# A change to a kernel

A Trainium2 kernel in raw Bass. Each change is traced through the code before it is run; then its result is given, and at the end why.

## The inputs

From the reference program:

~~~python
kernel_name = 'mk_xattn_ffn_d1_seqx_r4_ac5f2b'
~~~

The reference program's inputs, by name, type and shape:

~~~text
x: float32 [128, 128, 256]
ctx_1024: float32 [128, 128, 256]
L0_xattn_Wq: float32 [256, 256]
L0_xattn_bq: float32 [256]
L0_xattn_Wkv: float32 [256, 512]
L0_xattn_bkv: float32 [512]
L0_xattn_Wo: float32 [256, 256]
L0_xattn_bo: float32 [256]
L0_ffn_w_router: float32 [256]
L0_ffn_w_block: float32 [256, 256]
~~~

## The kernel

This version passes the check below.

~~~python
import math
from contextlib import ExitStack
import concourse.bass as bass
from concourse import mybir
def cross_attention_routed_ffn(
    nc: bass.Bass,
    x: bass.AP,
    ctx_in: bass.AP,
    w_q: bass.AP,
    b_q: bass.AP,
    w_kv: bass.AP,
    b_kv: bass.AP,
    w_o: bass.AP,
    b_o: bass.AP,
    w_router: bass.AP,
    w_block: bass.AP,
    out: bass.AP,
):
    f32 = mybir.dt.float32
    f32r = mybir.dt.float32r
    ALU = mybir.AluOpType
    ACT = mybir.ActivationFunctionType
    AX = mybir.AxisListType
    B, T, E = x.shape
    H = 16
    D = E // H
    P = 128
    C = E // P
    J = 4
    KEEP = int(T * 0.75)
    DROP = T - KEEP
    EPS = 1e-5
    LOWEST = -3.4028234663852886e38
    SCALE = 1.0 / D ** 0.5
    assert T == P and E == C * P and B % 16 == 0 and DROP % 8 == 0
    GROUP = 8
    R = 16
    CUBIC = 0.044715
    SLOPE = (2.0 / math.pi) ** 0.5
    ZW = E + 2
    ctx = ExitStack()
    with ctx:
        def sb(name, shape, dt=f32):
            return ctx.enter_context(nc.sbuf_tensor(name, shape, dt))
        def sem(name):
            return ctx.enter_context(nc.semaphore(name))
        x_sb = sb("x_sb", [P, R, E])
        c_sb = sb("c_sb", [P, 8, E])
        xhat = sb("xhat", [P, 4, E])
        t_hi = sb("t_hi", [P, 4, 2, C, 2 * T], f32r)
        t_lo = sb("t_lo", [P, 4, 2, C, 2 * T], f32r)
        q_raw = sb("q_raw", [P, 2, C, 2, T])
        q_eo = sb("q_eo", [P, 2, 2, C, 2, T])
        k_sb = sb("k_sb", [P, 2, C, 2 * T])
        v_sb = sb("v_sb", [P, 2, E])
        v_pad = sb("v_pad", [P, 2, H // 2, 3, D])
        e_sb = sb("e_sb", [P, 4, J, C, 2, T])
        o_sb = sb("o_sb", [P, 2, E])
        x1_sb = sb("x1_sb", [P, R, E])
        xt_sb = sb("xt_sb", [P, 2, E])
        z_sb = sb("z_sb", [P, R, ZW])
        g_sb = sb("g_sb", [P, 4, E])
        w_hi = {n: sb(f"w_{n}_hi", [P, C, E], f32r) for n in "qkv"}
        w_lo = {n: sb(f"w_{n}_lo", [P, C, E], f32r) for n in "qkv"}
        w_o_sb = sb("w_o_sb", [P, C, E])
        w_z_sb = sb("w_z_sb", [P, C, ZW])
        bq_sb = sb("bq_sb", [P, C])
        bk_sb = sb("bk_sb", [P, C])
        bv_sb = sb("bv_sb", [P, E])
        bo_sb = sb("bo_sb", [P, E])
        ident = sb("ident", [P, P])
        minus_mean = sb("minus_mean", [P, P])
        eps_sb = sb("eps_sb", [P, 2])
        minus_half = sb("minus_half", [P, 2])
        st1 = sb("st1", [P, 4, 6])
        mv1 = sb("mv1", [P, R, 2])
        neg_m1 = sb("neg_m1", [P, R])
        ve1 = sb("ve1", [P, R])
        rstd1 = sb("rstd1", [P, R])
        st2 = sb("st2", [P, 4, 6])
        mv2 = sb("mv2", [P, R, 2])
        ve2 = sb("ve2", [P, R])
        rstd2 = sb("rstd2", [P, R])
        neg_max = sb("neg_max", [P, 4, H])
        sums = sb("sums", [P, 4, H])
        recip = sb("recip", [P, 4, H])
        cand = sb("cand", [GROUP, T])
        top8 = sb("top8", [GROUP, 8])
        keep_row = sb("keep_row", [GROUP, T])
        half_keep = sb("half_keep", [P, 2, GROUP])
        drop_rstd = sb("drop_rstd", [P, 2, GROUP])
        alpha = sb("alpha", [P, 2, GROUP])
        beta = sb("beta", [P, 2, GROUP])
        raw = z_sb[:, :, :].rearrange("p b e -> p (b e)")
        raw_w, at = {}, 0
        for n in "qkv":
            raw_w[n] = raw[:, at:at + C * E].rearrange("p (c e) -> p c e", c=C)
            at += C * E
        ps_s = ctx.enter_context(nc.psum_tensor("ps_s", [P, J + 1, C, 2, T], f32))
        ps_t = ctx.enter_context(nc.psum_tensor("ps_t", [P, 512], f32))
        ps_a = ctx.enter_context(nc.psum_tensor("ps_a", [P, 512], f32))
        ps_q = ctx.enter_context(nc.psum_tensor("ps_q", [P, 512], f32))
        ps_attn, ps_v, ps_proj = ps_a[:, 0:E], ps_a[:, E:2 * E], ps_a[:, E:2 * E]
        ps_xt = ps_q[:, 0:E]
        ps_z = ps_t[:, 0:ZW]
        ps_fifth = ps_s[:, J, :, :, :].rearrange("p c q t -> p (c q t)")
        ps_cand, ps_keep, ps_mean = ps_fifth[0:GROUP, 0:T], ps_fifth[:, T:T + GROUP], ps_a[:, 0:ZW]
        def bank(b, j):
            return J if j == 0 and b % 2 == 1 else j
        def inputs_bank(b):
            return ps_a if b == 1 else ps_t
        def has(b):
            return 0 <= b < B
        def upto(b):
            return min(b + 1, B)
        def pair(b):
            return b % R // 2
        def landed(b):
            return b // R * 16 + 16
        x_in = [sem(f"x_in{i}") for i in range(8)]
        c_in = [sem(f"c_in{i}") for i in range(8)]
        stored = [sem(f"stored{i}") for i in range(8)]
        w_in = {n: sem(f"w_{n}_in") for n in "qkvoz"}
        qk_bias_in, vo_bias_in = sem("qk_bias_in"), sem("vo_bias_in")
        const_ready = sem("const_ready")
        mask_step = sem("mask_step")
        v_pad_zero = sem("v_pad_zero")
        bq_scaled = sem("bq_scaled")
        w_hi_ready = {n: sem(f"w_{n}_hi_ready") for n in "qkv"}
        w_lo_ready = {n: sem(f"w_{n}_lo_ready") for n in "qkv"}
        w_mean_mm, w_z_ready = sem("w_mean_mm"), sem("w_z_ready")
        st1_ready, mv1_ready, ve1_ready, rstd1_ready = sem("st1_r"), sem("mv1_r"), sem("ve1_r"), sem("rstd1_r")
        st2_ready, mv2_ready, ve2_ready, rstd2_ready = sem("st2_r"), sem("mv2_r"), sem("ve2_r"), sem("rstd2_r")
        xhat_ready = sem("xhat_ready")
        xb_ready = sem("xb_ready")
        t_mm = sem("t_mm")
        t_hi_ready = sem("t_hi_ready")
        t_lo_ready = sem("t_lo_ready")
        q_mm = sem("q_mm")
        q_raw_ready = sem("q_raw_ready")
        q_eo_zero = sem("q_eo_zero")
        q_eo_in = [sem(f"q_eo_in{i}") for i in range(2)]
        k_mm = sem("k_mm")
        k_ready = sem("k_ready")
        s_mm = [sem(f"s_mm{j}") for j in range(J)]
        max_ready = [sem(f"max_ready{j}") for j in range(J)]
        exp_ready = [sem(f"exp_ready{j}") for j in range(J)]
        recip_ready = sem("recip_ready")
        v_mm = sem("v_mm")
        v_ready = sem("v_ready")
        v_pad_ready = sem("v_pad_ready")
        a_mm = sem("a_mm")
        o_ready = sem("o_ready")
        o_mm = sem("o_mm")
        x1_ready = sem("x1_ready")
        xt_mm = sem("xt_mm")
        xt_ready = sem("xt_ready")
        z_mm = sem("z_mm")
        z_ready = sem("z_ready")
        square_ready = sem("square_ready")
        factor_ready = sem("factor_ready")
        cubic_ready = sem("cubic_ready")
        tanh_ready = sem("tanh_ready")
        gelu_ready, gelu_sum_ready = sem("gelu_ready"), sem("gelu_sum_ready")
        score_mm = sem("score_mm")
        cand_ready = sem("cand_ready")
        top_found = sem("top_found")
        top_dropped = sem("top_dropped")
        keep_row_ready = sem("keep_row_ready")
        keep_mm = sem("keep_mm")
        keep_col_ready = sem("keep_col_ready")
        beta_ready = sem("beta_ready")
        u_ready, u_act_ready = sem("u_ready"), sem("u_act_ready")
        square_act_ready, gelu_dve_ready = sem("square_act_ready"), sem("gelu_dve_ready")
        final_ready = sem("final_ready")
        block = ctx.enter_context(nc.Block())
        U_ON_ACT = tuple(range(B - 13, B - 8)) + tuple(range(B - 5, B))
        SQUARE_ON_ACT, GELU_ON_DVE = B - 5, B - 7
        def u_on_act(b):
            return sum(1 for n in U_ON_ACT if n <= b)
        @block.sync
        def _(sp):
            def load_x(b):
                if b % 2 == 0 and has(b):
                    if has(b - R):
                        sp.wait_ge(x1_ready, upto(b + 1 - R))
                    sp.dma_start(x_sb[:, b % R:b % R + 2, :],
                                 x[b:b + 2, :, :].rearrange("b t e -> t b e")).then_inc(x_in[pair(b)], 16)
            def load_c(b):
                if b % 2 == 0 and has(b):
                    if has(b - 8):
                        sp.wait_ge(t_mm, upto(b - 7))
                    sp.dma_start(c_sb[:, b % 8:b % 8 + 2, :],
                                 ctx_in[b:b + 2, :, :].rearrange("b t e -> t b e")).then_inc(c_in[pair(b)], 16)
            def store(b):
                if b % 2 == 0 and has(b):
                    sp.wait_ge(final_ready, upto(b + 1))
                    sp.dma_start(out[b:b + 2, :, :].rearrange("b t e -> t b e"),
                                 z_sb[:, b % R:b % R + 2, 0:E]).then_inc(stored[pair(b)], 16)
            def queries_even_odd(b):
                if b % 2 == 0 and has(b):
                    n = (b // 2) % 2
                    if b == 0:
                        sp.wait_ge(q_eo_zero, 1)
                    sp.wait_ge(q_raw_ready, upto(b + 1))
                    if has(b - 4):
                        sp.wait_ge(s_mm[J - 1], upto(b - 3))
                    for par in range(2):
                        for j in range(J):
                            rows = slice(32 * j + D * par, 32 * j + D * par + D)
                            sp.dma_start(q_eo[rows, n, par, :, :, :], q_raw[rows, n, :, :, :]).then_inc(q_eo_in[n], 16)
            load_x(0)
            sp.dma_start(raw_w["q"], w_q.rearrange("(c p) e -> p c e", p=P)).then_inc(w_in["q"], 16)
            load_c(0)
            sp.dma_start(raw_w["k"], w_kv[:, 0:E].rearrange("(c p) e -> p c e", p=P)).then_inc(w_in["k"], 16)
            load_x(2)
            with nc.allow_non_contiguous_dma(reason="vectors of 256 elements, once"):
                sp.dma_start(bq_sb[:, :], b_q.rearrange("(c p) -> p c", p=P)).then_inc(qk_bias_in, 16)
                sp.dma_start(bk_sb[:, :], b_kv[0:E].rearrange("(c p) -> p c", p=P)).then_inc(qk_bias_in, 16)
            load_c(2)
            load_x(4)
            sp.dma_start(raw_w["v"], w_kv[:, E:2 * E].rearrange("(c p) e -> p c e", p=P)).then_inc(w_in["v"], 16)
            load_c(4)
            load_x(6)
            sp.dma_start(w_z_sb[:, :, 0:E], w_block.rearrange("(c p) e -> p c e", p=P)).then_inc(w_in["z"], 16)
            with nc.allow_non_contiguous_dma(reason="a vector of 256 elements, once"):
                sp.dma_start(w_z_sb[:, :, E:E + 1], w_router.rearrange("(c p a) -> p c a", p=P, a=1)).then_inc(w_in["z"], 16)
            sp.dma_start(bv_sb[:, :], b_kv[E:2 * E].rearrange("(a e) -> a e", a=1).to_broadcast([P, E])).then_inc(vo_bias_in, 16)
            sp.dma_start(bo_sb[:, :], b_o.rearrange("(a e) -> a e", a=1).to_broadcast([P, E])).then_inc(vo_bias_in, 16)
            queries_even_odd(0)
            load_x(8)
            sp.dma_start(w_o_sb[:, :, :], w_o.rearrange("(c p) e -> p c e", p=P)).then_inc(w_in["o"], 16)
            load_c(6)
            load_x(10)
            load_x(12)
            queries_even_odd(2)
            for s in range(0, B + 18):
                queries_even_odd(s + 3)
                load_c(s + 8)
                store(s - 17)
                load_x(s + 13)
            for n in range(8):
                sp.wait_ge(stored[n], B)
        @block.tensor
        def _(pe):
            pe.wait_ge(const_ready, 1)
            for n in range(20):
                nc.tensor.transpose(ps_s[:, 0, 0, n % 2, :], ident[:, :], ident[:, :])
            def three_terms(dst, lhs, rhs):
                terms = [(a, b) for a, b in ((0, 0), (1, 0), (0, 1))]
                for c in range(C):
                    for n, (a, b) in enumerate(terms):
                        last = nc.tensor.matmul(dst, lhs(a, c), rhs(b, c), start=(c == 0 and n == 0),
                                                stop=(c == C - 1 and n == len(terms) - 1))
                return last
            def full_terms(dst, lhs, rhs):
                for c in range(C):
                    last = nc.tensor.matmul(dst, lhs(c), rhs(c), start=(c == 0), stop=(c == C - 1))
                return last
            def mean_of_block_weights():
                pe.wait_ge(w_in["z"], 32)
                pe.wait_ge(t_lo_ready, upto(1))
                full_terms(ps_mean, lambda c: minus_mean[:, :], lambda c: w_z_sb[:, c, :]).then_inc(w_mean_mm, 1)
            def scores(b):
                if not has(b):
                    return
                r2, h = (b // 2) % 2, b % 2
                if h == 0:
                    pe.wait_ge(q_eo_in[r2], (b // 4 + 1) * 128)
                    pe.wait_ge(k_ready, upto(b + 1))
                if has(b - 1):
                    pe.wait_ge(exp_ready[3], upto(b - 1))
                    pe.wait_ge(exp_ready[1], upto(b - 1))
                    pe.wait_ge(exp_ready[2], upto(b - 1))
                if has(b - 2):
                    pe.wait_ge(exp_ready[0], upto(b - 2))
                if b % GROUP == 5 and has(b - 13):
                    pe.wait_ge(cand_ready, upto(b - 13 + 7))
                if b % GROUP == 1 and has(b - 17):
                    pe.wait_ge(keep_col_ready, upto(b - 17 + 7))
                for c in range(C):
                    for j in range(J):
                        rows = slice(32 * j, 32 * j + 32)
                        mm = nc.tensor.matmul(ps_s[:, bank(b, j), c, :, :], k_sb[rows, r2, c, h * T:(h + 1) * T],
                                              q_eo[rows, r2, :, c, h, :], start=True, stop=True)
                        if c == C - 1:
                            mm.then_inc(s_mm[j], 1)
            def transpose_inputs(b):
                if not has(b):
                    return
                pe.wait_ge(xhat_ready, upto(b))
                if b % 2 == 0:
                    pe.wait_ge(c_in[pair(b)], landed(b))
                if has(b - 10):
                    pe.wait_ge(z_ready, upto(b - 10))
                elif b == 2:
                    pe.wait_ge(t_lo_ready, upto(0))
                elif b > 2:
                    pe.wait_ge(t_lo_ready, upto(b - 1))
                for kind in range(2):
                    for c in range(C):
                        src = (xhat[:, b % 4, c * P:(c + 1) * P] if kind == 0
                               else c_sb[:, b % 8, c * P:(c + 1) * P])
                        n = kind * C + c
                        mm = nc.tensor.transpose(inputs_bank(b)[:, n * T:(n + 1) * T], src, ident[:, :])
                mm.then_inc(t_mm, 1)
            def transpose_x1(b):
                if not has(b):
                    return
                pe.wait_ge(x1_ready, upto(b))
                if b % 2 == 1:
                    pe.wait_ge(k_ready, upto(b + 5))
                else:
                    pe.wait_ge(q_raw_ready, upto(b + 6))
                if not has(b + 6):
                    pe.wait_ge(xt_ready, upto(b - 1))
                for c in range(C):
                    mm = nc.tensor.transpose(ps_xt[:, c * T:(c + 1) * T], x1_sb[:, b % R, c * P:(c + 1) * P], ident[:, :])
                mm.then_inc(xt_mm, 1)
            def attention(b):
                if not has(b):
                    return
                pe.wait_ge(v_pad_ready, upto(b))
                if b == B - 2:
                    pe.wait_ge(v_ready, upto(b + 1))
                elif has(b - 1):
                    pe.wait_ge(x1_ready, upto(b - 1))
                for c in range(C):
                    for par in range(2):
                        for j in range(J):
                            mm = nc.tensor.matmul(ps_attn[32 * j:32 * j + 32, c * T:(c + 1) * T],
                                                  v_pad[:, b % 2, c * J + j, par:par + 2, :].rearrange("p a d -> p (a d)"),
                                                  e_sb[:, b % 4, j, c, par, :],
                                                  start=(par == 0), stop=(par == 1))
                mm.then_inc(a_mm, 1)
            def values(b):
                if not has(b):
                    return
                if b == 0:
                    pe.wait_ge(w_lo_ready["v"], 1)
                    pe.wait_ge(w_z_ready, 1)
                if b == B - 1:
                    pe.wait_ge(x1_ready, upto(b - 2))
                elif has(b - 1):
                    pe.wait_ge(o_ready, upto(b - 1))
                n, h = (b // 2) % 4, b % 2
                three_terms(ps_v,
                            lambda a, c: (t_hi, t_lo)[a][:, n, 1, c, h * T:(h + 1) * T],
                            lambda a, c: (w_hi, w_lo)[a]["v"][:, c, :]).then_inc(v_mm, 1)
            def block_product(b):
                if not has(b):
                    return
                pe.wait_ge(xt_ready, upto(b))
                pe.wait_ge(t_lo_ready, upto(b + 9))
                if has(b - 1) and not has(b + 9):
                    pe.wait_ge(z_ready, upto(b - 1))
                full_terms(ps_z,
                           lambda c: xt_sb[:, b % 2, c * T:(c + 1) * T],
                           lambda c: w_z_sb[:, c, :]).then_inc(z_mm, 1)
            def queries_or_keys(b, kind):
                if b % 2 or not has(b):
                    return
                w = "qk"[kind]
                if kind == 0:
                    pe.wait_ge(t_lo_ready, upto(b + 1))
                    if has(b - 7):
                        pe.wait_ge(xt_ready, upto(b - 7))
                    elif has(b - 2):
                        pe.wait_ge(k_ready, upto(b - 1))
                else:
                    pe.wait_ge(t_lo_ready, upto(b + 1))
                    if has(b - 6):
                        pe.wait_ge(xt_ready, upto(b - 6))
                    else:
                        pe.wait_ge(q_raw_ready, upto(b + 1))
                if b == 0:
                    pe.wait_ge(w_lo_ready[w], 1)
                for m in range(C):
                    mm = three_terms(ps_q[:, m * 2 * T:(m + 1) * 2 * T],
                                     lambda a, c: (w_hi, w_lo)[a][w][:, c, m * P:(m + 1) * P],
                                     lambda a, c: (t_hi, t_lo)[a][:, (b // 2) % 4, kind, c, :])
                mm.then_inc((q_mm, k_mm)[kind], 2)
            def projection(b):
                if not has(b):
                    return
                pe.wait_ge(o_ready, upto(b))
                pe.wait_ge(v_ready, upto(b + 1))
                if b == 0:
                    pe.wait_ge(w_in["o"], 16)
                full_terms(ps_proj,
                           lambda c: o_sb[:, b % 2, c * T:(c + 1) * T],
                           lambda c: w_o_sb[:, c, :]).then_inc(o_mm, 1)
            def candidates(b):
                if b % GROUP == 0 and has(b):
                    pe.wait_ge(z_ready, upto(b + 7))
                    pe.wait_ge(exp_ready[0], upto(b + 11))
                    r = b % R
                    nc.tensor.transpose(ps_cand, z_sb[:, r:r + GROUP, E], ident[:, :]).then_inc(score_mm, 8)
            def keep_columns(b):
                if b % GROUP == 0 and has(b):
                    pe.wait_ge(keep_row_ready, upto(b + 7))
                    pe.wait_ge(exp_ready[0], upto(b + 15))
                    nc.tensor.transpose(ps_keep, keep_row[:, :], ident[0:GROUP, 0:GROUP]).then_inc(keep_mm, 8)
            transpose_inputs(0)
            transpose_inputs(1)
            queries_or_keys(0, 0)
            transpose_inputs(2)
            queries_or_keys(0, 1)
            transpose_inputs(3)
            scores(0)
            transpose_inputs(4)
            queries_or_keys(2, 0)
            mean_of_block_weights()
            transpose_inputs(5)
            scores(1)
            transpose_inputs(6)
            queries_or_keys(2, 1)
            values(0)
            queries_or_keys(4, 0)
            attention(0)
            for s in range(2, B - 1):
                scores(s)
                transpose_inputs(s + 5)
                values(s - 1)
                queries_or_keys(s + 2, 1)
                queries_or_keys(s + 3, 0)
                keep_columns(s - 16)
                candidates(s - 12)
                projection(s - 2)
                block_product(s - 4)
                transpose_x1(s - 3)
                attention(s - 1)
            scores(B - 1)
            values(B - 2)
            projection(B - 3)
            block_product(B - 5)
            transpose_x1(B - 4)
            values(B - 1)
            attention(B - 2)
            keep_columns(B - 16)
            transpose_x1(B - 3)
            block_product(B - 4)
            projection(B - 2)
            attention(B - 1)
            transpose_x1(B - 2)
            projection(B - 1)
            block_product(B - 3)
            transpose_x1(B - 1)
            block_product(B - 2)
            block_product(B - 1)
            candidates(B - 8)
            keep_columns(B - 8)
        @block.scalar
        def _(act):
            def weights_high(n):
                act.wait_ge(w_in[n], 16)
                nc.scalar.activation(w_hi[n][:, :, :], raw_w[n], ACT.Copy,
                                     scale=SCALE if n == "q" else 1.0).then_inc(w_hi_ready[n], 1)
            def exps(b, j):
                if not has(b):
                    return
                act.wait_ge(max_ready[j], upto(b))
                if j == 3 and has(b - 4):
                    act.wait_ge(a_mm, upto(b - 4))
                for c in range(C):
                    for par in range(2):
                        h = c * 2 * J + 2 * j + par
                        last = nc.scalar.activation(e_sb[:, b % 4, j, c, par, :], ps_s[:, bank(b, j), c, par, :], ACT.Exp,
                                                    bias=neg_max[:, b % 4, h:h + 1],
                                                    accum_out=sums[:, b % 4, h:h + 1])
                last.then_inc(exp_ready[j], 1)
            def inputs_high(b):
                if has(b):
                    act.wait_ge(t_mm, upto(b))
                    if has(b - 8):
                        act.wait_ge(v_mm, upto(b - 8))
                    n, h = (b // 2) % 4, b % 2
                    nc.scalar.copy(t_hi[:, n, :, :, h * T:(h + 1) * T].rearrange("p k c t -> p (k c) t"),
                                   inputs_bank(b)[:, :].rearrange("p (n t) -> p n t", t=T)).then_inc(t_hi_ready, 1)
            def attention_copy(b):
                if has(b):
                    act.wait_ge(a_mm, upto(b))
                    if has(b - 2):
                        act.wait_ge(o_mm, upto(b - 2))
                    nc.scalar.copy(o_sb[:, b % 2, :], ps_attn).then_inc(o_ready, 1)
            def gelu_square(b):
                act.wait_ge(z_ready, upto(b))
                if b - 4 < GELU_ON_DVE:
                    act.wait_ge(gelu_ready, upto(b - 4))
                else:
                    act.wait_ge(gelu_dve_ready, b - 4 - GELU_ON_DVE + 1)
                nc.scalar.activation(g_sb[:, b % 4, :], z_sb[:, b % R, 0:E], ACT.Square).then_inc(square_act_ready, 1)
            def unprocessed(b):
                g, k, r = (b // GROUP) % 2, b % GROUP, b % R
                act.wait_ge(beta_ready, upto(b))
                act.wait_ge(xt_mm, upto(b))
                nc.scalar.activation(x1_sb[:, r, :], x1_sb[:, r, :], ACT.Identity, bias=beta[:, g, k:k + 1],
                                     scale=alpha[:, g, k:k + 1]).then_inc(u_act_ready, 1)
            def gelu_tanh(b):
                if has(b):
                    act.wait_ge(cubic_ready, upto(b))
                    nc.scalar.activation(g_sb[:, b % 4, :], g_sb[:, b % 4, :], ACT.Tanh, scale=SLOPE).then_inc(tanh_ready, 1)
            weights_high("q")
            weights_high("k")
            inputs_high(0)
            inputs_high(1)
            inputs_high(2)
            weights_high("v")
            inputs_high(3)
            exps(0, 3)
            inputs_high(4)
            exps(0, 2)
            inputs_high(5)
            exps(0, 1)
            exps(0, 0)
            exps(1, 3)
            inputs_high(6)
            exps(1, 2)
            exps(1, 1)
            exps(1, 0)
            for s in range(2, B):
                attention_copy(s - 2)
                gelu_tanh(s - 7)
                inputs_high(s + 5)
                exps(s, 3)
                exps(s, 2)
                exps(s, 1)
                exps(s, 0)
            attention_copy(B - 2)
            gelu_square(B - 5)
            gelu_tanh(B - 7)
            gelu_square(B - 4)
            attention_copy(B - 1)
            gelu_tanh(B - 6)
            for b in range(B - 13, B - 8):
                unprocessed(b)
            gelu_tanh(B - 5)
            gelu_square(B - 3)
            gelu_tanh(B - 4)
            gelu_square(B - 2)
            gelu_tanh(B - 3)
            gelu_square(B - 1)
            gelu_tanh(B - 2)
            gelu_tanh(B - 1)
            for b in range(B - 5, B):
                unprocessed(b)
        @block.vector
        def _(dve):
            nc.vector.memset(v_pad[:, :, :, :, :], 0.0).then_inc(v_pad_zero, 1)
            def weights_low(n):
                dve.wait_ge(w_hi_ready[n], 1)
                nc.vector.scalar_tensor_tensor(w_lo[n][:, :, :], raw_w[n], SCALE if n == "q" else 1.0,
                                               w_hi[n][:, :, :].bitcast(f32), ALU.mult,
                                               ALU.subtract).then_inc(w_lo_ready[n], 1)
            def centre_block_weights():
                dve.wait_ge(w_mean_mm, 1)
                for c in range(C):
                    last = nc.vector.tensor_tensor(w_z_sb[:, c, :], w_z_sb[:, c, :], ps_mean, ALU.add)
                last.then_inc(w_z_ready, 1)
            def maxima(b, j):
                if not has(b):
                    return
                dve.wait_ge(s_mm[j], upto(b))
                nc.vector.tensor_reduce(neg_max[:, b % 4, :].rearrange("p (c j q) -> p j c q", c=C, j=J)[:, j, :, :],
                                        ps_s[:, bank(b, j), :, :, :], AX.X, ALU.max, negate=True).then_inc(max_ready[j], 1)
            def x1_transposed(b):
                if has(b):
                    dve.wait_ge(xt_mm, upto(b))
                    if has(b - 2):
                        dve.wait_ge(z_mm, upto(b - 2))
                    nc.vector.tensor_copy(xt_sb[:, b % 2, :], ps_xt).then_inc(xt_ready, 1)
            def residual(b):
                if has(b):
                    dve.wait_ge(o_mm, upto(b))
                    dve.wait_ge(xb_ready, upto(b))
                    nc.vector.tensor_tensor(x1_sb[:, b % R, :], ps_proj, x_sb[:, b % R, :],
                                            ALU.add).then_inc(x1_ready, 1)
            def stats2(b):
                if has(b):
                    dve.wait_ge(x1_ready, upto(b))
                    nc.vector.bn_stats(st2[:, b % 4, :], x1_sb[:, b % R, :]).then_inc(st2_ready, 1)
            def aggregate2(b):
                if has(b):
                    dve.wait_ge(st2_ready, upto(b))
                    nc.vector.bn_aggr(mv2[:, b % R, :], st2[:, b % 4, :]).then_inc(mv2_ready, 1)
            def stats1(b):
                if has(b):
                    if b % 2 == 0:
                        dve.wait_ge(x_in[pair(b)], landed(b))
                    nc.vector.bn_stats(st1[:, b % 4, :], x_sb[:, b % R, :]).then_inc(st1_ready, 1)
            def aggregate1(b):
                if has(b):
                    dve.wait_ge(st1_ready, upto(b))
                    nc.vector.bn_aggr(mv1[:, b % R, :], st1[:, b % 4, :]).then_inc(mv1_ready, 1)
            def inverse_sums(b):
                if has(b):
                    dve.wait_ge(exp_ready[0], upto(b))
                    nc.vector.reciprocal(recip[:, b % 4, :], sums[:, b % 4, :]).then_inc(recip_ready, 1)
            def inputs_low(b):
                if has(b):
                    n, h = (b // 2) % 4, b % 2
                    dve.wait_ge(t_hi_ready, upto(b))
                    part = (slice(None), n, slice(None), slice(None), slice(h * T, (h + 1) * T))
                    nc.vector.tensor_tensor(t_lo[part].rearrange("p k c t -> p (k c) t"),
                                            inputs_bank(b)[:, :].rearrange("p (n t) -> p n t", t=T),
                                            t_hi[part].rearrange("p k c t -> p (k c) t").bitcast(f32),
                                            ALU.subtract).then_inc(t_lo_ready, 1)
            def queries(b):
                if b % 2 == 0 and has(b):
                    dve.wait_ge(q_mm, upto(b + 1))
                    if has(b - 4):
                        dve.wait_ge(q_eo_in[(b // 2) % 2], b // 4 * 128)
                    if b == 0:
                        dve.wait_ge(qk_bias_in, 32)
                        nc.vector.tensor_scalar(bq_sb[:, :], bq_sb[:, :], SCALE, None, ALU.mult).then_inc(bq_scaled, 1)
                        dve.wait_ge(bq_scaled, 1)
                    nc.vector.tensor_tensor(q_raw[:, (b // 2) % 2, :, :, :].rearrange("p c b t -> p c (b t)"),
                                            ps_q[:, :].rearrange("p (c t) -> p c t", c=C),
                                            bq_sb[:, :].rearrange("p (c a) -> p c a", a=1).to_broadcast([P, C, 2 * T]),
                                            ALU.add).then_inc(q_raw_ready, 2)
            def keys(b):
                if b % 2 == 0 and has(b):
                    dve.wait_ge(k_mm, upto(b + 1))
                    if has(b - 4):
                        dve.wait_ge(s_mm[J - 1], upto(b - 3))
                    if b == 0:
                        dve.wait_ge(qk_bias_in, 32)
                    nc.vector.tensor_tensor(k_sb[:, (b // 2) % 2, :, :],
                                            ps_q[:, :].rearrange("p (c t) -> p c t", c=C),
                                            bk_sb[:, :].rearrange("p (c a) -> p c a", a=1).to_broadcast([P, C, 2 * T]),
                                            ALU.add).then_inc(k_ready, 2)
            def values_and_bias(b):
                if has(b):
                    dve.wait_ge(v_mm, upto(b))
                    if b == 0:
                        dve.wait_ge(vo_bias_in, 32)
                    if has(b - 2):
                        dve.wait_ge(v_pad_ready, upto(b - 2))
                    nc.vector.tensor_tensor(v_sb[:, b % 2, :], ps_v, bv_sb[:, :], ALU.add).then_inc(v_ready, 1)
            def product_scaled(b):
                if has(b):
                    dve.wait_ge(z_mm, upto(b))
                    dve.wait_ge(rstd2_ready, upto(b))
                    if b % 2 == 0 and has(b - R):
                        dve.wait_ge(stored[pair(b)], landed(b - R))
                    if b == 0:
                        dve.wait_ge(w_lo_ready["v"], 1)
                    nc.vector.tensor_scalar(z_sb[:, b % R, :], ps_z, rstd2[:, b % R:b % R + 1], None,
                                            ALU.mult).then_inc(z_ready, 1)
            def gelu_product(b):
                dve.wait_ge(tanh_ready, upto(b))
                nc.vector.scalar_tensor_tensor(z_sb[:, b % R, 0:E], g_sb[:, b % 4, :], 1.0, z_sb[:, b % R, 0:E],
                                               ALU.add, ALU.mult).then_inc(gelu_dve_ready, 1)
            def router(b, step):
                if b % GROUP or not has(b):
                    return
                if step == 0:
                    dve.wait_ge(score_mm, upto(b + 7))
                    nc.vector.tensor_scalar(cand[:, :], ps_cand[:, ::-1], -1.0, None, ALU.mult).then_inc(cand_ready, 8)
                elif step <= 8:
                    rnd, replace = divmod(step - 1, 2)
                    if replace:
                        dve.wait_ge(top_found, b + 2 * rnd + 2)
                        nc.vector.match_replace(cand[:, :], top8[:, :], cand[:, :], LOWEST).then_inc(top_dropped, 2)
                    else:
                        if rnd == 0:
                            dve.wait_ge(cand_ready, b + 8)
                        else:
                            dve.wait_ge(top_dropped, b + 2 * rnd)
                        nc.vector.max(top8[:, :], cand[:, :]).then_inc(top_found, 2)
                elif step == 9:
                    dve.wait_ge(top_dropped, b + 8)
                    if has(b - 1):
                        dve.wait_ge(keep_mm, b)
                    nc.vector.tensor_scalar(keep_row[:, ::-1], cand[:, :], LOWEST, None, ALU.is_gt).then_inc(keep_row_ready, 8)
                elif step == 10:
                    dve.wait_ge(keep_mm, b + 8)
                    dve.wait_ge(rstd2_ready, b + 8)
                    g, r = (b // GROUP) % 2, b % R
                    nc.vector.scalar_tensor_tensor(drop_rstd[:, g, :], ps_keep, -1.0, rstd2[:, r:r + GROUP], ALU.add, ALU.mult)
                    nc.vector.tensor_scalar(half_keep[:, g, :], ps_keep, 0.5, None, ALU.mult).then_inc(keep_col_ready, 8)
            def final(b):
                if has(b):
                    if b in U_ON_ACT:
                        dve.wait_ge(u_act_ready, u_on_act(b))
                    else:
                        dve.wait_ge(u_ready, b + 1 - u_on_act(b))
                    if b < GELU_ON_DVE:
                        dve.wait_ge(gelu_ready, upto(b))
                    else:
                        dve.wait_ge(gelu_dve_ready, b - GELU_ON_DVE + 1)
                    k, r = b % GROUP, b % R
                    nc.vector.scalar_tensor_tensor(z_sb[:, r, 0:E], z_sb[:, r, 0:E], half_keep[:, (b // GROUP) % 2, k:k + 1],
                                                   x1_sb[:, r, :], ALU.mult, ALU.add).then_inc(final_ready, 1)
            for b in range(2):
                stats1(b)
                aggregate1(b)
            weights_low("q")
            for b in range(2, 4):
                stats1(b)
                aggregate1(b)
            weights_low("k")
            inputs_low(0)
            inputs_low(1)
            for b in range(4, 6):
                stats1(b)
                aggregate1(b)
            queries(0)
            inputs_low(2)
            keys(0)
            weights_low("v")
            inputs_low(3)
            maxima(0, 3)
            maxima(0, 2)
            maxima(0, 1)
            maxima(0, 0)
            inputs_low(4)
            queries(2)
            for b in range(6, 8):
                stats1(b)
                aggregate1(b)
            inputs_low(5)
            centre_block_weights()
            maxima(1, 3)
            maxima(1, 2)
            maxima(1, 1)
            maxima(1, 0)
            inverse_sums(0)
            inputs_low(6)
            keys(2)
            values_and_bias(0)
            for b in range(8, 10):
                stats1(b)
                aggregate1(b)
            queries(4)
            for s in range(2, B):
                x1_transposed(s - 4)
                if s >= 4:
                    stats1(s + 10)
                aggregate2(s - 3)
                router(s - 15, 6)
                if s >= 4:
                    aggregate1(s + 10)
                maxima(s, 3)
                maxima(s, 2)
                inputs_low(s + 5)
                values_and_bias(s - 1)
                inverse_sums(s - 1)
                maxima(s, 1)
                queries(s + 3)
                router(s - 16, 10)
                router(s - 14, 5)
                router(s - 15, 7)
                router(s - 13, 2)
                router(s - 12, 0)
                keys(s + 2)
                residual(s - 2)
                maxima(s, 0)
                if s == B - 1:
                    values_and_bias(B - 1)
                router(s - 12, 1)
                router(s - 13, 3)
                final(s - 16)
                stats2(s - 2)
                router(s - 15, 8)
                product_scaled(s - 4)
                router(s - 13, 4)
                router(s - 15, 9)
                if s < 4:
                    for b in range(2 * s + 6, 2 * s + 8):
                        stats1(b)
                        aggregate1(b)
            x1_transposed(B - 4)
            aggregate2(B - 3)
            inverse_sums(B - 1)
            router(B - 16, 10)
            x1_transposed(B - 3)
            product_scaled(B - 4)
            gelu_product(B - 7)
            residual(B - 2)
            stats2(B - 2)
            aggregate2(B - 2)
            final(B - 16)
            final(B - 15)
            x1_transposed(B - 2)
            gelu_product(B - 6)
            residual(B - 1)
            stats2(B - 1)
            aggregate2(B - 1)
            product_scaled(B - 3)
            x1_transposed(B - 1)
            final(B - 14)
            gelu_product(B - 5)
            product_scaled(B - 2)
            final(B - 13)
            final(B - 12)
            gelu_product(B - 4)
            product_scaled(B - 1)
            final(B - 11)
            for step in range(9):
                router(B - 8, step)
            router(B - 8, 9)
            gelu_product(B - 3)
            router(B - 8, 10)
            gelu_product(B - 2)
            gelu_product(B - 1)
            final(B - 10)
            final(B - 9)
            for b in range(B - 8, B):
                final(b)
        @block.gpsimd
        def _(pool):
            nc.gpsimd.memset(ident[:, :], 0.0).then_inc(mask_step, 1)
            nc.gpsimd.memset(eps_sb[:, :], EPS).then_inc(mask_step, 1)
            nc.gpsimd.memset(minus_half[:, :], -0.5).then_inc(mask_step, 1)
            nc.gpsimd.memset(w_z_sb[:, :, E + 1:E + 2], 0.0).then_inc(mask_step, 1)
            nc.gpsimd.memset(minus_mean[:, :], -1.0 / E).then_inc(mask_step, 1)
            pool.wait_ge(mask_step, 5)
            nc.gpsimd.affine_select(out=ident[:, :], in_=ident[:, :], compare_op=ALU.not_equal, fill=1.0, base=0,
                                    pattern=[[-1, P]], channel_multiplier=1).then_inc(const_ready, 1)
            nc.gpsimd.memset(q_eo[:, :, :, :, :, :], 0.0).then_inc(q_eo_zero, 1)
            pool.wait_ge(v_pad_zero, 1)
            def rstd1_of_pair(b):
                if b % 2 == 0 and has(b):
                    r = slice(b % R, b % R + 2)
                    pool.wait_ge(mv1_ready, upto(b + 1))
                    nc.gpsimd.tensor_tensor(ve1[:, r], mv1[:, r, 1], eps_sb[:, :], ALU.add).then_inc(ve1_ready, 2)
                    nc.gpsimd.tensor_scalar(neg_m1[:, r], mv1[:, r, 0], -1.0, None, ALU.mult)
                    pool.wait_ge(ve1_ready, upto(b + 1))
                    nc.gpsimd.tensor_tensor(rstd1[:, r], ve1[:, r], minus_half[:, :], ALU.pow).then_inc(rstd1_ready, 2)
            def normalise(b):
                if has(b):
                    r = b % R
                    pool.wait_ge(rstd1_ready, upto(b))
                    if has(b - 4):
                        pool.wait_ge(t_mm, upto(b - 4))
                    nc.gpsimd.tensor_scalar(xhat[:, b % 4, :], x_sb[:, r, :], neg_m1[:, r:r + 1], rstd1[:, r:r + 1],
                                            ALU.add, ALU.mult).then_inc(xhat_ready, 1)
            def input_and_bias(b):
                if has(b):
                    pool.wait_ge(xhat_ready, upto(b))
                    if b == 0:
                        pool.wait_ge(vo_bias_in, 32)
                    nc.gpsimd.tensor_tensor(x_sb[:, b % R, :], x_sb[:, b % R, :], bo_sb[:, :],
                                            ALU.add).then_inc(xb_ready, 1)
            def values_over_sums(b):
                if has(b):
                    pool.wait_ge(recip_ready, upto(b))
                    pool.wait_ge(v_ready, upto(b))
                    if has(b - 2):
                        pool.wait_ge(a_mm, upto(b - 2))
                    nc.gpsimd.tensor_tensor(v_pad[:, b % 2, :, 0:3:2, :],
                                            v_sb[:, b % 2, :].rearrange("p (g q d) -> p g q d", q=2, d=D),
                                            recip[:, b % 4, :].rearrange("p (g q a) -> p g q a", q=2, a=1)
                                            .to_broadcast([P, H // 2, 2, D]),
                                            ALU.mult).then_inc(v_pad_ready, 1)
            def rstd2_of_pair(b):
                if b % 2 == 0 and has(b):
                    r = slice(b % R, b % R + 2)
                    pool.wait_ge(mv2_ready, upto(b + 1))
                    nc.gpsimd.tensor_tensor(ve2[:, r], mv2[:, r, 1], eps_sb[:, :], ALU.add).then_inc(ve2_ready, 2)
                    pool.wait_ge(ve2_ready, upto(b + 1))
                    nc.gpsimd.tensor_tensor(rstd2[:, r], ve2[:, r], minus_half[:, :], ALU.pow).then_inc(rstd2_ready, 2)
            def rstd2_of_one(b):
                pool.wait_ge(mv2_ready, upto(b))
                nc.gpsimd.tensor_tensor(ve2[:, b % R:b % R + 1], mv2[:, b % R:b % R + 1, 1], eps_sb[:, 0:1], ALU.add).then_inc(ve2_ready, 1)
                pool.wait_ge(ve2_ready, upto(b))
                nc.gpsimd.tensor_tensor(rstd2[:, b % R:b % R + 1], ve2[:, b % R:b % R + 1], minus_half[:, 0:1],
                                        ALU.pow).then_inc(rstd2_ready, 1)
            def gelu_square(b):
                if has(b):
                    pool.wait_ge(z_ready, upto(b))
                    if has(b - 4):
                        pool.wait_ge(gelu_ready, upto(b - 4))
                    nc.gpsimd.tensor_tensor(g_sb[:, b % 4, :], z_sb[:, b % R, 0:E], z_sb[:, b % R, 0:E],
                                            ALU.mult).then_inc(square_ready, 1)
            def gelu_factor(b):
                if has(b):
                    if b < SQUARE_ON_ACT:
                        pool.wait_ge(square_ready, upto(b))
                    else:
                        pool.wait_ge(square_act_ready, b - SQUARE_ON_ACT + 1)
                    nc.gpsimd.tensor_scalar(g_sb[:, b % 4, :], g_sb[:, b % 4, :], CUBIC, 1.0,
                                            ALU.mult, ALU.add).then_inc(factor_ready, 1)
            def gelu_cubic(b):
                if has(b):
                    pool.wait_ge(factor_ready, upto(b))
                    nc.gpsimd.tensor_tensor(g_sb[:, b % 4, :], g_sb[:, b % 4, :], z_sb[:, b % R, 0:E],
                                            ALU.mult).then_inc(cubic_ready, 1)
            def gelu_sum(b):
                if has(b):
                    pool.wait_ge(tanh_ready, upto(b))
                    nc.gpsimd.tensor_scalar(g_sb[:, b % 4, :], g_sb[:, b % 4, :], 1.0, 1.0,
                                            ALU.add, ALU.mult).then_inc(gelu_sum_ready, 1)
            def gelu_product(b):
                if has(b):
                    pool.wait_ge(gelu_sum_ready, upto(b))
                    nc.gpsimd.tensor_tensor(z_sb[:, b % R, 0:E], g_sb[:, b % 4, :], z_sb[:, b % R, 0:E],
                                            ALU.mult).then_inc(gelu_ready, 1)
            def scale_and_shift(b):
                if b % GROUP == 0 and has(b):
                    g, r = (b // GROUP) % 2, b % R
                    pool.wait_ge(keep_col_ready, upto(b + 7))
                    nc.gpsimd.tensor_tensor(beta[:, g, :], drop_rstd[:, g, :], mv2[:, r:r + GROUP, 0], ALU.mult)
                    nc.gpsimd.tensor_scalar(alpha[:, g, :], drop_rstd[:, g, :], -1.0, 1.0, ALU.mult, ALU.add).then_inc(beta_ready, 8)
            def unprocessed(b):
                if has(b):
                    g, k, r = (b // GROUP) % 2, b % GROUP, b % R
                    pool.wait_ge(beta_ready, upto(b))
                    pool.wait_ge(xt_mm, upto(b))
                    nc.gpsimd.tensor_scalar(x1_sb[:, r, :], x1_sb[:, r, :], alpha[:, g, k:k + 1], beta[:, g, k:k + 1],
                                            ALU.mult, ALU.add).then_inc(u_ready, 1)
            rstd1_of_pair(0)
            normalise(0)
            normalise(1)
            rstd1_of_pair(2)
            normalise(2)
            normalise(3)
            rstd1_of_pair(4)
            normalise(4)
            normalise(5)
            input_and_bias(0)
            input_and_bias(1)
            rstd1_of_pair(6)
            normalise(6)
            normalise(7)
            input_and_bias(2)
            input_and_bias(3)
            values_over_sums(0)
            rstd1_of_pair(8)
            for s in range(2, 4):
                values_over_sums(s - 1)
                normalise(s + 6)
                input_and_bias(2 * s)
                input_and_bias(2 * s + 1)
                rstd1_of_pair(2 * s + 6)
            normalise(10)
            for s in range(4, B):
                normalise(s + 7)
                rstd1_of_pair(s + 9)
                rstd2_of_pair(s - 4)
                gelu_square(s - 5)
                values_over_sums(s - 1)
                scale_and_shift(s - 16)
                unprocessed(s - 16)
                gelu_factor(s - 5)
                gelu_sum(s - 7)
                input_and_bias(s + 4)
                gelu_cubic(s - 5)
                gelu_product(s - 7)
            rstd2_of_pair(B - 4)
            gelu_factor(B - 5)
            scale_and_shift(B - 16)
            values_over_sums(B - 1)
            gelu_cubic(B - 5)
            unprocessed(B - 16)
            unprocessed(B - 15)
            rstd2_of_one(B - 2)
            gelu_factor(B - 4)
            gelu_cubic(B - 4)
            unprocessed(B - 14)
            rstd2_of_one(B - 1)
            gelu_factor(B - 3)
            gelu_cubic(B - 3)
            gelu_factor(B - 2)
            gelu_cubic(B - 2)
            gelu_factor(B - 1)
            gelu_cubic(B - 1)
            scale_and_shift(B - 8)
            for b in range(B - 8, B - 5):
                unprocessed(b)
_INS = ["x", "ctx_1024", "L0_xattn_Wq", "L0_xattn_bq", "L0_xattn_Wkv", "L0_xattn_bkv", "L0_xattn_Wo", "L0_xattn_bo",
        "L0_ffn_w_router", "L0_ffn_w_block"]
def kernel(**inputs):
    import numpy as _np
    import concourse.bacc as _bacc
    from concourse import mybir as _mybir
    from concourse.bass_utils import run_bass_kernel_spmd as _run
    nc = _bacc.Bacc("TRN2", target_bir_lowering=False, num_devices=1)
    arrays, args = {}, []
    for name in _INS:
        a = _np.ascontiguousarray(inputs[name])
        arrays[f"in_{name}"] = a
        args.append(nc.dram_tensor(f"in_{name}", a.shape, _mybir.dt.from_np(a.dtype), kind="ExternalInput").ap())
    shape = inputs["x"].shape
    args.append(nc.dram_tensor("out", shape, _mybir.dt.float32, kind="ExternalOutput").ap())
    cross_attention_routed_ffn(nc, *args)
    r = _run(nc, [arrays], core_ids=[0])
    return r.results[0]["out"]
~~~

## The check

Each version is built for the chip and then run in the instruction-level simulator with its race detector on. The run must end, and the outputs must be finite and agree with the reference within bounds. A version can fail by a data race, a semaphore race, a deadlock, NaN or inf, wrong values, a read of memory that it has not written, or a refusal by the build. The simulator fills memory that was never written with NaN and refuses most reads of bytes that still belong to an earlier tile.

## Change 1, to the kernel above

~~~diff
--- before.py
+++ after.py
@@ -261,23 +261,18 @@
                 pe.wait_ge(w_in["z"], 32)
                 pe.wait_ge(t_lo_ready, upto(1))
                 full_terms(ps_mean, lambda c: minus_mean[:, :], lambda c: w_z_sb[:, c, :]).then_inc(w_mean_mm, 1)
+            def pair_ready(b):
+                if b % 2 == 0 and has(b):
+                    pe.wait_ge(q_eo_in[(b // 2) % 2], (b // 4 + 1) * 128)
+                    pe.wait_ge(k_ready, upto(b + 1))
             def scores(b):
                 if not has(b):
                     return
                 r2, h = (b // 2) % 2, b % 2
-                if h == 0:
-                    pe.wait_ge(q_eo_in[r2], (b // 4 + 1) * 128)
-                    pe.wait_ge(k_ready, upto(b + 1))
+                if b == 0:
+                    pair_ready(b)
                 if has(b - 1):
-                    pe.wait_ge(exp_ready[3], upto(b - 1))
                     pe.wait_ge(exp_ready[1], upto(b - 1))
-                    pe.wait_ge(exp_ready[2], upto(b - 1))
-                if has(b - 2):
-                    pe.wait_ge(exp_ready[0], upto(b - 2))
-                if b % GROUP == 5 and has(b - 13):
-                    pe.wait_ge(cand_ready, upto(b - 13 + 7))
-                if b % GROUP == 1 and has(b - 17):
-                    pe.wait_ge(keep_col_ready, upto(b - 17 + 7))
                 for c in range(C):
                     for j in range(J):
                         rows = slice(32 * j, 32 * j + 32)
@@ -285,6 +280,11 @@
                                               q_eo[rows, r2, :, c, h, :], start=True, stop=True)
                         if c == C - 1:
                             mm.then_inc(s_mm[j], 1)
+            def router_bank_free(b):
+                if b % GROUP == 5 and has(b - 13):
+                    pe.wait_ge(cand_ready, upto(b - 13 + 7))
+                if b % GROUP == 1 and has(b - 17):
+                    pe.wait_ge(keep_col_ready, upto(b - 17 + 7))
             def transpose_inputs(b):
                 if not has(b):
                     return
@@ -417,6 +417,7 @@
             queries_or_keys(2, 1)
             values(0)
             queries_or_keys(4, 0)
+            pair_ready(2)
             attention(0)
             for s in range(2, B - 1):
                 scores(s)
@@ -427,8 +428,10 @@
                 keep_columns(s - 16)
                 candidates(s - 12)
                 projection(s - 2)
+                pair_ready(s + 1)
                 block_product(s - 4)
                 transpose_x1(s - 3)
+                router_bank_free(s + 1)
                 attention(s - 1)
             scores(B - 1)
             values(B - 2)
@@ -738,20 +741,21 @@
                 if s >= 4:
                     stats1(s + 10)
                 aggregate2(s - 3)
+                router(s - 13, 2)
+                router(s - 14, 4)
                 router(s - 15, 6)
+                router(s - 16, 8)
                 if s >= 4:
                     aggregate1(s + 10)
                 maxima(s, 3)
                 maxima(s, 2)
+                router(s - 16, 9)
+                values_and_bias(s - 1)
                 inputs_low(s + 5)
-                values_and_bias(s - 1)
                 inverse_sums(s - 1)
                 maxima(s, 1)
                 queries(s + 3)
                 router(s - 16, 10)
-                router(s - 14, 5)
-                router(s - 15, 7)
-                router(s - 13, 2)
                 router(s - 12, 0)
                 keys(s + 2)
                 residual(s - 2)
@@ -760,18 +764,19 @@
                     values_and_bias(B - 1)
                 router(s - 12, 1)
                 router(s - 13, 3)
+                router(s - 14, 5)
+                router(s - 15, 7)
                 final(s - 16)
                 stats2(s - 2)
-                router(s - 15, 8)
                 product_scaled(s - 4)
-                router(s - 13, 4)
-                router(s - 15, 9)
                 if s < 4:
                     for b in range(2 * s + 6, 2 * s + 8):
                         stats1(b)
                         aggregate1(b)
+            router(B - 16, 8)
             x1_transposed(B - 4)
             aggregate2(B - 3)
+            router(B - 16, 9)
             inverse_sums(B - 1)
             router(B - 16, 10)
             x1_transposed(B - 3)
~~~

### Trace

1. The hunks, in order.
 - PE helpers: new `pair_ready(b)` holds the `q_eo_in` and `k_ready` waits. `scores` calls it only for b = 0, drops `exp_ready[3]`, `exp_ready[2]` and `exp_ready[0]`, and loses the two router waits. It touches ps_s banks 0 to 4, k_sb and q_eo.
 - New `router_bank_free(b)` holds the `cand_ready` and `keep_col_ready` waits (bank 4).
 - PE prologue: `pair_ready(2)` before `attention(0)`.
 - PE loop: `pair_ready(s + 1)` after `projection(s - 2)`, `router_bank_free(s + 1)` before `attention(s - 1)`.
 - DVE loop, first half: router steps 2, 4, 6 and 8 move to the top, 9 follows the second maxima, and `values_and_bias(s - 1)` goes ahead of `inputs_low(s + 5)`. This touches cand, top8, keep_row, ps_a and ps_t.
 - DVE loop, second half: steps 5 and 7 go after 3; the late 4, 8 and 9 go.
 - DVE epilogue: `router(B - 16, 8)` and `router(B - 16, 9)` added.

2. Do scores(b) still wait for the readers of their banks? ACT issues `exps(s, 3)`, `exps(s, 2)`, `exps(s, 1)`, `exps(s, 0)`. Banks 1, 2 and 3 are rewritten each b; j = 0 alternates between banks 0 and 4, so its previous reader is exps(b-2, 0). The remaining wait is `pe.wait_ge(exp_ready[1], upto(b - 1))`. For b = 2 that is value 2: exps(1,1) is complete, and exps(1,2), exps(1,3) and exps(0,0) lie before it on ACT. The Trainium skill's PSUM page calls ScalarE's queue strict FIFO and says engine-attached increments fire on completion. The four activations inside one `exps` already increment only through `last`. exps(b-1, 0) may still run, but reads the other of banks 0 and 4. For b = 1, value 1 covers exps(0,3) and exps(0,2) while j = 0 writes bank 4.

3. Are the DVE reads of those banks covered too? Each `exps` waits `max_ready[j]`, so the maxima precede the exps that precede the increment. For j = 0, exps(b-2, 0) waited `max_ready[0]`. The rewrite of `neg_max[:, b % 4]` follows `s_mm[j]` of b, which follows exps(b-1, 1), later than every exps of b-4. Closed.

4. Does each pair still get its data wait? `pair_ready` acts for even b. Pair 0 is called in scores(0), pair 2 in the prologue, pair 4 at s = 3, pair B-2 at s = B-3. At s = B-2 the argument B-1 is odd. All even b are covered, and the odd member follows on the same queue. Values: pair 4 waits `q_eo_in[0]` for 256, eight DMAs of 16 twice, and `k_ready` for 6.

5. Can the earlier pair wait deadlock? Take s = 3, pair 4. keys(4) is `keys(s + 2)` of DVE iteration 2, fed by `queries_or_keys(s + 2, 1)` of PE iteration 2. queries(4) is in the DVE prologue. The SP copy of pair 4 waits `s_mm[3]` for upto(1) = 2, scores(1). Nothing needs attention(2), which lies behind the wait. In the prologue, keys(2) precedes `values_and_bias(0)` on DVE, its matmul precedes on PE, and the SP copy of pair 2 needs only `q_raw_ready` 4. No cycle.
 The shared `q_eo_in[n]`: pair b+4's DMAs are issued after `s_mm` upto(b+1), behind pair_ready(b) on PE, so no increment of the next round can meet this wait.

6. Bank 4 and cand: group 0's transpose is at s = 12, and the next bank-4 scores are scores(13). `router_bank_free(13)` at s = 12 waits `cand_ready` for upto(7) = 8, incremented by router(0,0) in DVE iteration 12. What precedes that on DVE? maxima of 12, v of 11, `inputs_low(17)` and recip of 11, all supplied by PE work issued before the wait. candidates(0) itself waits `exp_ready[0]` of b = 11, so the last bank-4 reader is finished. attention(11), placed behind, is not needed: exps(12,3) needs a_mm only of b = 8. Closed.

7. Bank 4 and keep: keep_columns(0) is at s = 16, scores(17) next. `router_bank_free(17)` at s = 16 waits `keep_col_ready` 8 from router(0,10), DVE iteration 16. Step 9 now runs in the same DVE iteration, after maxima(16,2). PE reaches keep_columns(0) after scores(16), transpose_inputs(21), values(15) and the keys of 18. Those keys need `xt_ready` of 12, DVE's first op of iteration 16, and `t_lo_ready` through 19. Step 9 is not behind anything PE issues after keep_columns, and step 10 needs only `keep_mm` 8 and rstd2 of 7. No cycle. The last call, router_bank_free(B-1) at s = B-2, covers the last scores.

8. Router order for group g: iteration g+12 has 0, 1; g+13 has 2, 3; g+14 has 4, 5; g+15 has 6, 7; g+16 has 8, 9, 10. Was any step lost or doubled? Eleven steps, each once, ascending. Thresholds for g = 0: step 2 waits `top_found` 2, step 3 `top_dropped` 2, step 4 `top_found` 4, step 8 `top_found` 8, step 9 `top_dropped` 8. Every same-engine dependence on cand and top8 has its semaphore. Step 0 of group 8 is at iteration 20, after step 9 at 16. keep_row's rewrite waits `keep_mm` for the previous group.

9. Group B-16 at the end: steps 6, 7 at s = B-1, then 8, 9, 10 in the epilogue. PE's keep_columns(B-16) sits behind attention(B-2), which needs v_pad of B-2 and `v_ready` of B-1, both before router(B-16,8) or independent of it. x1_transposed(B-4), ahead of step 9, needs transpose_x1(B-4), issued before keep_columns. Group B-8 keeps its own loop of steps.

10. `values_and_bias(s - 1)` before `inputs_low(s + 5)`: could values(s-1) need t_lo of s+5? PE runs `transpose_inputs(s + 5)` first, which for s = 2 waits t_lo through 6, done in the prologue; from b = 10 it waits `z_ready` of s-5, from DVE iteration s-1. values(s-1) waits `o_ready` of s-2, from ACT's attention_copy before its own inputs_high(s+5). No dependence on inputs_low(s+5). `v_pad_ready` of s-3 comes from Pool iteration s-2.

11. Banks after that swap: ps_t is still guarded, since block_product(s-4) waits `t_lo_ready` of s+5. ps_a is guarded because projection(s-2) waits `v_ready` of s-1 and attention(s-1) waits v_pad. t_lo's old slot is protected by t_hi_ready, behind ACT's `v_mm` wait for b-8.

12. Weighing: no missing order, no cycle and no count error was found. The riskiest new access is the scores write to banks 2, 3 and 0/4 with only one exp wait, closed by `exp_ready[1]` upto(b-1) and ScalarE's in-order queue. Second is step 9 feeding keep_columns in the same iteration, closed in step 7. Arithmetic is unchanged, so the forecast is a pass.

Verdict before the run: it passes the check (chance of passing: 91 in 100).

### Result

The version passed the check.

## Why change 1 passed

A near version deadlocked:

~~~text
DeadlockException: Deadlock detected!
simulate(): machine quiescent with 7 timeline(s) still parked — deadlock:
  Core 0: DVE waits for PE, PE waits for DVE.
  Core 0: DVE is stuck at I-18785 (EventSemaphore, just before kernel.py:683): keep_mm (Sem198) is 112 and must be >= 120. PE I-9819 (Matmult, kernel.py:403) would add 8, but comes 1 instruction after I-9818, where PE is stuck; 1 more instruction would add to it.
  Core 0: PE is stuck at I-9818 (EventSemaphore, just before kernel.py:403): keep_row_ready (Sem197) is 112 and must be >= 120. DVE I-18871 (TensorScalarPtr, kernel.py:678) would add 8, but comes 60 instructions after I-18785, where DVE is stuck.
[cut]
~~~

From that version to this one:

~~~diff
--- before.py
+++ after.py
@@ -774,6 +774,8 @@
                         stats1(b)
                         aggregate1(b)
+            router(B - 16, 8)
             x1_transposed(B - 4)
             aggregate2(B - 3)
+            router(B - 16, 9)
             inverse_sums(B - 1)
             router(B - 16, 10)
~~~

The easiest place to break was the tail of the router pipeline. Moving steps 8 and 9 from `s - 15` to `s - 16` leaves the group at B - 16 with only steps 0 to 7 done when the DVE loop ends at s = B - 1. The epilogue lines `router(B - 16, 8)` and `router(B - 16, 9)` complete it before `router(B - 16, 10)`.

The near version lacks both. Its DVE reached step 10's `dve.wait_ge(keep_mm, b + 8)`: needed 120, held 112, so b = 112 and B = 128. PE was stuck before the `keep_columns(B - 16)` transpose, at `pe.wait_ge(keep_row_ready, upto(b + 7))`, also 112 against 120. The DVE instruction named as the next to add 8, 60 instructions later, is likely step 9 of group B - 8. Step 9 of group 112 had no instruction at all. The rule comes from the code and the message: each queue is in order, so when the remaining increments for each engine's wait all lie behind the other engine's wait, neither wait ever ends.

The dropped exp waits hold because `pe.wait_ge(exp_ready[1], upto(b - 1))` covers j = 3, 2 and 1 of b - 1 and j = 0 of b - 2. That rests on the skill's PSUM page, which calls ScalarE's queue strict FIFO, and on the order of the `exps` calls.

The trace in hindsight. The forecast was right. Step 9 decided it, with step 8's count of eleven steps per group; step 2 closed the removed waits. One sentence in step 7 is false: `router_bank_free(B-1)` "covers the last scores". With B = 128, 127 % 8 = 7, so that call adds no wait. The last effective calls are for b = 121 (`keep_col_ready` 112) and b = 125 (`cand_ready` 120), issued at s = 120 and s = 124; `keep_columns(112)` comes after `scores(127)`. The conclusion stands. Step 1 is also wrong to list router step 6 among those that move to the top: `router(s - 15, 6)` is an unchanged line there, and only steps 2, 4 and 8 are moved to it. Nothing later rests on that. The pass settles the cycle questions of steps 5 to 7, 9 and 10 in the simulator. It does not settle the chip: a chip run is not run.

To carry over. When steps of a software-pipelined sequence move to a later loop iteration, count the steps of the last group across loop and epilogue, and check that each one feeding another engine's wait is issued before the step that waits on that engine.
